# A change to a kernel

A Trainium2 kernel in raw Bass. Each change is traced through the code before it is run; then its result is given, and at the end why.

## The inputs

The reference program's inputs, by name, type and shape:

~~~text
x: float32 [16, 256, 256]
ctx_1024: float32 [16, 256, 256]
mask_BxS2_if1: int32 [16, 256]
L0_attn_w_qkv: float32 [768, 256]
L0_attn_w_proj: float32 [256, 256]
L0_attn_q_norm_w: float32 [16]
L0_attn_k_norm_w: float32 [16]
L0_xattn_Wq: float32 [256, 256]
L0_xattn_Wk: float32 [256, 256]
L0_xattn_Wv: float32 [256, 256]
L0_xattn_Wo: float32 [256, 256]
L0_ffn_routing_token: float32 [256]
L0_ffn_gamma_l: float32 [256]
L0_ffn_w1_l: float32 [128, 256]
L0_ffn_b1_l: float32 [128]
L0_ffn_w2_l: float32 [256, 128]
L0_ffn_b2_l: float32 [256]
L0_ffn_gamma_h: float32 [256]
L0_ffn_w1_h: float32 [1024, 256]
L0_ffn_b1_h: float32 [1024]
L0_ffn_w2_h: float32 [256, 1024]
L0_ffn_b2_h: float32 [256]
~~~

## The kernel

This version passes the check below. Parts that the changes do not touch are left out, as marked.

~~~python
from contextlib import ExitStack
import numpy as np
import concourse.bass as bass
from concourse import mybir
B, T, D, H = 16, 256, 256, 16
HD = D // H
P = 128
TT = T // P
C = D // P
HC = P // HD
TERMS_Q = (0, 0, 0, 1, 1, 2)
TERMS_K = (0, 1, 2, 0, 1, 0)
# ... lines 13 to 18 left out
HG = 4
NG = H // HG
NB = T // VW
PG = NG // C
# ... lines 23 to 26 left out
def build(nc, io):
# ... lines 28 to 31 left out
    with ctx:
        def sb(name, shape, dt=f32):
            return ctx.enter_context(nc.sbuf_tensor(name, shape, dt))
        def sem(name):
            return ctx.enter_context(nc.semaphore(name))
# ... lines 37 to 52 left out
        maski = sb("maski", [B, T], i32); maskf = sb("maskf", [B, T]); maskb = sb("maskb", [B, T], bf16)
        xT = sb("xT", [P, C, T]); xTp = [sb(f"xT{part}", [P, C, T], f32r) for part in ("high", "low")]
        ctxT = sb("ctxT", [P, C, T]); ctxp = [sb(f"ctx{part}", [P, C, T], f32r) for part in ("high", "low")]
        x1T = sb("x1T", [P, C, T])
        xnh = sb("xnh", [P, C, T], f32r); xnl = sb("xnl", [P, C, T], f32r)
        x0 = sb("x0", [P, TT, D]); x1c = sb("x1c", [P, TT, D])
        y = [None, sb("y1", [P, TT, D]), sb("y2", [P, TT, D]), sb("y3", [P, TT, D])]
        st = [None] + [sb(f"st{a}", [P, TT, 6]) for a in (1, 2, 3)]
        mv = [None] + [sb(f"mv{a}", [P, TT, 2]) for a in (1, 2, 3)]
        rstd = [None] + [sb(f"rstd{a}", [P, TT]) for a in (1, 2, 3)]
        ve = [None] + [sb(f"ve{a}", [P, TT]) for a in (1, 2, 3)]
        nmean3 = sb("nmean3", [P, TT])
        xo = [None, sb("x1", [P, TT, D]), sb("x2", [P, TT, D]), sb("x3", [P, TT, D])]
        sq = sb("sq", [P, TT, 2 * D]); ss = sb("ss", [P, TT, 2 * H]); rr = sb("rr", [P, TT, 2 * H]); ms = sb("ms", [P, TT, 2 * H]); nt = sb("nt", [P, TT, 2 * H])
        qn = sb("qn", [P, TT, 2 * D]); rot = sq; qc = sb("qc", [P, TT, 2 * D]); qr = sb("qr", [P, TT, 2 * D])
        xn = sb("xn", [P, TT, D])
        part2 = sb("part2", [P, TT]); ss2 = sb("ss2", [P, TT])
        x2b = sb("x2b", [P, TT, D]); rr2 = sb("rr2", [P, TT]); ssm = sb("ssm", [P, TT])
        warm = sb("warm", [P, 1])
        minus_half = sb("minus_half", [P, TT])
        nat = [None] + [[sb(f"nat{a}{s}", [P, 3, C * T], bf16) for s in "qk"] for a in (1, 2)]
        rest = sb("rest", [P, C * T])
        stk = [None] + [[sb(f"stk{a}{s}", [K_ALL, H, T], bf16) for s in "qk"] for a in (1, 2)]
        va1 = [sb(f"va1{n}", [P, TT, H, VW]) for n in "ab"]; va2 = sb("va2", [P, TT, H, VW])
        mx3 = sb("mx3", [P, H, 3])
        mx2 = sb("mx2", [P, TT, H])
        nm = [None] + [sb(f"nm{a}", [P, TT, H]) for a in (1, 2)]
        nr = [None] + [sb(f"nr{a}", [P, TT, H]) for a in (1, 2)]
# ... lines 81 to 87 stand in the diff
        g = sb("g", [P, FCH, T])
        b2 = y[3]
        staged = pr[:, :, :].rearrange("p h t -> p (h t)")
        wqk1raw = staged[:, 0:2 * C * D].rearrange("p (c n) -> p c n", c=C)
        wv1raw = staged[:, 2 * C * D:3 * C * D].rearrange("p (c n) -> p c n", c=C)
        wk2raw, wv2raw = [staged[:, n * C * D:(n + 1) * C * D].rearrange("p (c n) -> p c n", c=C) for n in (3, 4)]
        w1raw = g[:, :, :].rearrange("p j t -> p (j t)").rearrange("p (c n) -> p c n", c=C)
        kb = nc.dram_tensor("kb", [B, T], bf16)
        bank = [ctx.enter_context(nc.psum_tensor(f"bank{i}", [P, 512], f32)) for i in range(8)]
        bankb = [bk[:, :].bitcast(bf16) for bk in bank]
        OT_BANK, FFN_BANK = 3, 4
        QK1_BANK, V_BANK = (4, 7), (None, 5, 7)
        X1T_BANK, XNT_BANK = 6, 7
        MAX_BANK = (None, 3, 7)
        PROJ_BANK = (None, 6, 7)
        SPLIT_BANK = (None, (5, 6), (6, 5))
        HIDDEN_BANK = (4, 3)
        def two(name):
            return [None, sem(name + "1"), sem(name + "2")]
        s_xhigh = sem("xT_high_ready"); s_xlow = sem("xT_low_ready"); s_whalf = sem("self_weights_halved"); s_chalf = sem("cross_weights_halved"); s_chigh = sem("ctx_high_ready"); s_clow = sem("ctx_low_ready")
        s_wqk1 = sem("wqk1_loaded"); s_wself = sem("self_weights_loaded"); s_wcross = sem("cross_weights_loaded"); s_wffn = sem("ffn_weights_loaded")
        s_const = sem("consts_ready"); s_mask = sem("keybias_step"); s_rows = sem("fixed_rows_ready")
        s_table = sem("rope_table_step"); s_scaled = sem("ffn_weights_scaled"); s_halved = sem("w1_high_ready"); s_w1 = sem("w1_halves_ready"); s_xnhigh = sem("xn_high_ready")
        s_kb = sem("keybias_stored"); s_pool = sem("pool_step")
        s_xT = sem("xT_loaded"); s_ctxT = sem("ctxT_loaded"); s_x0 = sem("x0_loaded")
        s_qk1 = sem("qk1_ready"); s_sq = sem("squares_ready"); s_ss = sem("dve_ss");
        s_qn = sem("qn_ready"); s_rot = sem("pool_rot"); s_rope = sem("rope_ready")
        s_v = two("v_ready"); s_va = two("va_ready")
        s_nat = two("nat_ready"); s_hi = two("hi_ready"); s_rest = two("dve_rest"); s_mid = two("dve_mid")
        s_split = two("split_ready"); s_stk = two("stack_loaded")
# ... lines 118 to 124 stand in the diff
        s_bn = [None] + [sem(f"dve_bn{a}") for a in (1, 2, 3)]
        s_mv = [None] + [sem(f"dve_mv{a}") for a in (1, 2, 3)]
        s_rs = [None] + [sem(f"dve_rs{a}") for a in (1, 2, 3)]
        s_ve = [None] + [sem(f"var{a}_ready") for a in (1, 2, 3)]
        s_x = [None] + [sem(f"x{a}_ready") for a in (1, 2, 3)]
        s_nm3 = sem("negated_mean3_ready"); s_x1t = sem("x1T_ready"); s_x1T = sem("x1T_copied")
        s_p2 = sem("dve_part2"); s_ss2 = sem("dve_ss2"); s_sc2 = sem("scale2_ready"); s_ssm = sem("ssm_ready"); s_xn = sem("xn_ready")
        s_xnt = sem("xnT_ready"); s_xnT = sem("xnT_low_ready"); s_x2b = sem("x2b_ready"); s_x1c = sem("x1c_ready"); s_new = sem("dve_newton")
        s_h = sem("hidden_ready"); s_g = sem("gelu_ready"); s_out = sem("out_stored"); s_warm = sem("exp_table_loaded")
        def wait(eng, s, value):
            if isinstance(value, int) and value <= 0:
                return
            eng.wait_ge(s, value)
        def wait_apart(eng, *waits):
            for s, value in waits:
                wait(eng, s, value)
        def tokens(dram, b):
            return dram[bass.ds(b, 1)].rearrange("o (t p) d -> p (o t) d", p=P)
        def dims(dram, b):
            return dram[bass.ds(b, 1)].rearrange("o (c p) t -> p (o c) t", p=P)
        def first(b):
            return isinstance(b, int) and b == 0
        def starting(b):
            return b == 0
        def live(b):
            return not isinstance(b, int) or 0 <= b < B
# ... lines 151 to 153 left out
        turns = [turn for i in range(B + 1) for turn in (("S", 1, i), ("S", 2, i - 1), ("T", 1, i), ("T", 2, i - 1))
                 if 0 <= turn[2] < B]
        RING = (0, 1, 2)
        def ring_bank(kind, a, b, h):
            return bank[RING[(H * turns.index((kind, a, b)) + h) % len(RING)]]
# ... lines 159 to 198 left out
        def _(sp):
# ... lines 200 to 217 left out
            def stacks(a, b):
                if a == 2 and (first(b) or b == B - 1):
                    sp.wait_ge(s_st[1], H * (b + 1))
                elif a == 2 or b > 1:
                    sp.wait_ge(s_st[a], H * b)
                if a == 2:
                    if first(b):
                        sp.wait_ge(s_rows, 3)
                    load(stack_of(2, b)[1][ROW_BIAS:ROW_BIAS + 1, :, :],
                         kb.ap()[bass.ds(b, 1), :].rearrange("o (h t) -> o h t", h=1).to_broadcast([1, H, T]), s_stk[2])
# ... lines 228 to 230 left out
            def maxima(a, b):
                sp.wait_ge(s_mT[a], b + 1)
                load(stack_of(a, b)[0][ROW_MAX:ROW_MAX + 3, :, :], mT[a][:, :], s_ml[a])
            def step(i):
# ... lines 235 to 240 left out
                if live(s):
                    maxima(1, s)
                if live(c):
                    maxima(2, c)
# ... lines 245 to 258 left out
        def _(pe):
# ... lines 260 to 276 left out
            def four_transposes(k, src):
                for c in range(C):
                    for t in range(TT):
                        last = nc.tensor.transpose(bank[k][:, c * T + t * P:c * T + (t + 1) * P],
                                                   src[:, t, c * P:(c + 1) * P], idf[:, :])
                return last
            def qk1(b, t):
# ... lines 284 to 289 left out
                elif t == 1 and live(b - 3):
                    pe.wait_ge(s_mT[2], b - 2)
                halves_proj(bank[QK1_BANK[t]][:, :], xTp, t, wqk1, 2 if first(b) else 0).then_inc(s_qk1, 1)
            def v1(b):
# ... lines 294 to 297 left out
                elif live(b - 1):
                    pe.wait_ge(s_rest[1], 2 * (b - 1) + 1)
                for t in range(TT):
                    last = halves_proj(bank[V_BANK[1]][:, t * D:(t + 1) * D], xTp, t, wv1)
# ... lines 302 to 305 left out
            def k2(b):
# ... lines 307 to 311 left out
                elif live(b - 1):
                    pe.wait_ge(s_rest[2], 2 * (b - 1) + 1)
                for m in range(C):
                    out = bank[SPLIT_BANK[2][1]][:, m * T:(m + 1) * T]
# ... lines 316 to 319 left out
            def v2(b):
                if live(b - 1):
                    pe.wait_ge(s_y[2], b)
                elif live(b + 2):
                    pe.wait_ge(s_qn, TT * (b + 3))
                for t in range(TT):
                    last = halves_proj(bank[V_BANK[2]][:, t * D:(t + 1) * D], ctxp, t, wv2)
                last.then_inc(s_v[2], 1)
            def q2(b):
                pe.wait_ge(s_x1T, b + 1)
                for c in range(C):
                    last = dim_proj(bank[SPLIT_BANK[2][0]][:, c * T:(c + 1) * T], wq2, c * P, x1T)
                last.then_inc(s_nat[2], 1)
            def transpose_xn(b):
                pe.wait_ge(s_xn, TT * (b + 1))
                if live(b + 1):
                    pe.wait_ge(s_mT[2], b + 2)
                four_transposes(XNT_BANK, xn).then_inc(s_xnt, 1)
            def hidden(b, j):
                if j == 0:
                    if first(b):
                        pe.wait_ge(s_w1, 1)
                    pe.wait_ge(s_xnT, b + 1)
                    if live(b + 4):
                        pe.wait_ge(s_qn, TT * (b + 4) + 1)
                    else:
# ... lines 346 to 352 stand in the diff
                    pe.wait_ge(s_g, FCH * b + j - 1)
                out = bank[HIDDEN_BANK[j % 2]][:, 0:T]
                products = [(w, x, c) for w, x in ((w1h, xnh), (w1h, xnl), (w1l, xnh)) for c in range(C)]
                for n, (w, x, c) in enumerate(products):
                    last = mm(out, w[:, c, j * P:(j + 1) * P], x[:, c, :], n == 0, n == len(products) - 1)
                last.then_inc(s_h, 1)
            def transpose_qk1(b):
                pe.wait_ge(s_rope, TT * (b + 1))
                pe.wait_ge(s_va[1], b + 1)
                four_transposes(SPLIT_BANK[1][0], qr[:, :, 0:D]).then_inc(s_nat[1], 1)
                if live(b - 2):
                    pe.wait_ge(s_rest[2], 2 * (b - 1))
                wait(pe, s_rest[1], 2 * b)
                four_transposes(SPLIT_BANK[1][1], qr[:, :, D:2 * D]).then_inc(s_nat[1], 1)
            def scores(a, b, h):
                if h == 0:
                    if a == 1 and b <= 1:
                        pe.wait_ge(s_rows, 3 * (b + 1))
                    pe.wait_ge(s_stk[a], 16 * NSTK[a] * (b + 1))
                wait_ring(pe, "S", a, b, h)
                out = ring_bank("S", a, b, h)
                q, kk = stack_of(a, b)
                on_pe = a in MASKED_ON_PE
                if on_pe:
                    blocks = out[:, 0:3 * P].rearrange("p (k t) -> p k t", k=3)
                    mm(blocks[:, 0:3:2, :], idb[:, :], cmaskb[:, :, :], True, False, True)
                mm(out[:, 0:P], q[0:K_MAX, h, 0:P], kk[0:K_MAX, h, 0:P], not on_pe, not on_pe, True)
                mm(out[:, P:3 * P], q[0:K_MAX, h, P:T], kk[0:K_MAX, h, :], not on_pe, True, True)\
                    .then_inc(s_s[a], 1)
            def transpose_max(a, b):
                pe.wait_ge(s_mp[a], b + 1)
                if a == 2:
                    pe.wait_ge(s_va[2], b + 1)
                else:
# ... lines 387 to 394 stand in the diff
            def scores_t(a, b, h):
                if h == 0:
                    pe.wait_ge(s_ml[a], 16 * (b + 1))
                wait_ring(pe, "T", a, b, h)
                out = ring_bank("T", a, b, h)
                q, kk = stack_of(a, b)
                mm(out[:, 0:T], kk[0:K_ALL, h, 0:P], q[0:K_ALL, h, :], True, True)
                mm(out[:, T:3 * P], kk[0:K_ALL, h, P:T], q[0:K_ALL, h, P:T], True, True).then_inc(s_st[a], 1)
            def values(a, b, gr):
                pe.wait_ge(s_prob[a], H * b + HG * (gr + 1))
                if gr == 0:
                    pe.wait_ge(s_va[a], b + 1)
# ... lines 407 to 417 stand in the diff
                        h = HG * gr + j
                        out = bank[OT_BANK][VW * j:VW * (j + 1), :]
                        if key == 0:
                            mm(out[:, 0:T], v[:, 0, h, :], pr[:, h % (2 * HG), 0:T], True, False, True)
                        else:
                            last = mm(out[:, P:T], v[:, 1, h, :], pr[:, h % (2 * HG), T:3 * P], False, True, True)
                last.then_inc(s_pv[a], 1)
            def out_proj(a, b):
                if first(b):
                    pe.wait_ge(s_wcross, 16 * N_CROSS)
                if a == 1:
                    if live(b + 1):
                        pe.wait_ge(s_rest[1], 2 * (b + 2))
                    else:
                        pe.wait_ge(s_rest[2], 2 * b)
                else:
                    if live(b + 3):
                        pe.wait_ge(s_qn, TT * (b + 4))
                    else:
                        wait(pe, s_xnT, b)
                pe.wait_ge(s_onT[a], C * (b + 1))
                for t in range(TT):
                    last = tok_proj(bank[PROJ_BANK[a]][:, t * D:(t + 1) * D], onT[a], t, (None, wo1, wo2)[a], 0, D)
                last.then_inc(s_o[a], 1)
            def ffn_out(b, t, j):
                if t == 0 and j == 0:
                    pe.wait_ge(s_g, FCH * (b + 1))
                last = mm(bank[FFN_BANK][:, t * D:(t + 1) * D], g[:, j, t * P:(t + 1) * P], w2[:, j, :],
# ... lines 446 to 454 left out
            def step(i):
# ... lines 456 to 461 left out
                if live(f):
                    add(OUT2_AT[0], values, 2, f, NG - 1)
# ... lines 464 to 493 left out
                if live(s):
                    for gr in range(NG - 1):
                        add(HG * gr + VALUES_AFTER, values, 1, s, gr)
                phase((lambda h: scores_t(1, s, h)) if live(s) else None, others)
                others = {}
                if live(s):
                    add(K2_AT, k2, s)
                    add(OUT1_AT[0], values, 1, s, NG - 1)
                if live(i + 2) and not first(i + 1):
                    add(QK1_AT[0], qk1, i + 2, 0)
                if live(i + 2) and not first(i + 1):
                    add(QK1_AT[1], qk1, i + 2, 1)
                if live(s):
                    add(OUT1_AT[1], out_proj, 1, s)
                if live(i + 2):
                    add(V1_AT, v1, i + 2)
                if live(c):
                    for gr in range(NG - 1):
                        add(HG * gr + VALUES_AFTER, values, 2, c, gr)
                phase((lambda h: scores_t(2, c, h)) if live(c) else None, others)
            pe.wait_ge(s_whalf, 1)
            pe.wait_ge(s_const, 1)
            iterations(step)
        @block.scalar
        def _(act):
            def copy(out, in_):
                return nc.scalar.activation(out, in_, ACT.Copy)
            def copy_v(a, b):
                act.wait_ge(s_v[a], b + 1)
                wait(act, s_pv[a], NG * (b - 1) if a == 1 else NG * b)
                copy(values_of(a, b)[:, :, :, 0:HD], bank[V_BANK[a]][:, :].rearrange("p (t h d) -> p t h d", t=TT, h=H))\
# ... lines 525 to 542 stand in the diff
                copy_dims(x1T, X1T_BANK).then_inc(s_x1T, 1)
            def copy_xn(b):
                act.wait_ge(s_xnt, b + 1)
                wait(act, s_h, FCH * b)
                copy_dims(xnh, XNT_BANK).then_inc(s_xnhigh, 1)
            def high_ctx(b):
                act.wait_ge(s_ctxT, 16 * (b + 1))
                wait(act, s_v[2], b)
                copy(ctxp[0][:, :, :], ctxT[:, :, :]).then_inc(s_chigh, 1)
            def high_x(b):
                act.wait_ge(s_xT, 16 * (b + 1))
                wait(act, s_v[1], b)
                copy(xTp[0][:, :, :], xT[:, :, :]).then_inc(s_xhigh, 1)
            def exponential(a, b, h):
                act.wait_ge(s_st[a], H * b + h + 1)
                if h >= 2 * HG:
                    act.wait_ge(s_pv[a], NG * b + h // HG - 1)
                elif a == 1:
                    wait(act, s_pv[2], NG * (b - 1) - 2 + h // HG + 1)
                    wait(act, s_pv[1], NG * b)
                elif live(b + 1):
                    act.wait_ge(s_pv[1], NG * (b + 1) + 3 + h // HG)
                else:
                    act.wait_ge(s_pv[2], NG * (b - 1) + 3 + h // HG)
                nc.scalar.activation(pr[:, h % (2 * HG), :], ring_bank("T", a, b, h)[:, 0:3 * P], ACT.Exp, scale=HD ** -0.5)\
                    .then_inc(s_exp[a], 1)
            def gelu(b, j):
                act.wait_ge(s_h, FCH * b + j + 1)
                if j == 0:
                    if first(b):
                        act.wait_ge(s_wffn, 16 * N_FFN)
                        act.wait_ge(s_w1, 1)
                    wait(act, s_o[3], b)
                nc.scalar.activation(g[:, j, :], bank[HIDDEN_BANK[j % 2]][:, 0:T], ACT.Gelu, bias=b1[:, j:j + 1])\
                    .then_inc(s_g, 1)
            def load_ffn():
                load(w1raw[:, :, 0:LIGHT * P], io["w1h"].rearrange(chunks, p=P), s_wffn)
                load(w1raw[:, :, LIGHT * P:FCH * P], io["w1l"].rearrange(chunks, p=P), s_wffn)
                load(w2[:, 0:LIGHT, :], io["w2h"].rearrange(chunks, p=P), s_wffn)
                load(w2[:, LIGHT, :], io["w2l"], s_wffn)
                load(b1[:, 0:LIGHT], io["b1h"], s_wffn)
                load(b1[:, LIGHT:FCH], io["b1l"], s_wffn)
                load(gam[:, :, :], io["gam"], s_wffn)
# ... lines 586 to 598 stand in the diff
                        gelu(l, j)
                wait(act, s_warm, i + 2)
                nc.scalar.activation(warm[:, :], minus_half[:, 0:1], ACT.Exp).then_inc(s_warm, 1)
                if first(i + 1):
                    high_x(i + 2)
                if live(i + 1):
                    high_part(1, i + 1, 0, 0)
                    high_part(1, i + 1, 1, 1)
                if first(i + 1):
                    stack_keys(i + 1, 0)
                    squares(i + 2, 0)
                    squares(i + 2, 1)
                    stack_keys(i + 1, 1)
                    stack_keys(i + 1, 2)
                if live(c):
                    copy_v(2, c)
                if live(i + 2) and not first(i + 1):
                    high_x(i + 2)
                if live(s):
# ... lines 618 to 642 stand in the diff
                if first(i + 1):
                    act.wait_ge(s_stk[1], 16 * NSTK[1])
                    load_ffn()
            def squares(b, t):
                act.wait_ge(s_qk1, TT * b + t + 1)
                wait(act, s_ss, TT * b)
                wait(act, s_rope, TT * b)
                nc.scalar.activation(sq[:, t, :], bank[QK1_BANK[t]][:, :], ACT.Square).then_inc(s_sq, 1)
            def high_part(a, b, s, nth):
                act.wait_ge(s_nat[a], 2 * b + nth + 1)
                wait(act, s_stk[a], 16 * NSTK[a] * b)
                copy(nat[a][s][:, 0, :], bank[SPLIT_BANK[a][s]][:, :]).then_inc(s_hi[a], 1)
            def load(dst, src, s):
                act.dma_start(dst, src).then_inc(s, 16)
            def stack_keys(b, part):
                act.wait_ge((s_hi, s_mid, s_split)[part][1], 2 * b + 2)
                for r in range(len(TERMS_K)):
                    if TERMS_K[r] == part:
                        load(stack_of(1, b)[1][r * HD:(r + 1) * HD, :, :], nat[1][1][:, part, :], s_stk[1])
            chunks = "(c p) n -> p c n"
            for w, name in ((wk2raw, "wk2"), (wv2raw, "wv2"), (wo1, "wo1"), (wq2, "wq2"), (wo2, "wo2")):
                load(w[:, :, :], io[name].rearrange(chunks, p=P), s_wcross)
            act.wait_ge(s_const, 1)
            iterations(step)
        @block.vector
        def _(dve):
            V = nc.vector
            def take_rest(a, b, s, nth):
# ... lines 671 to 674 left out
                elif a == 1:
                    wait(dve, s_split[2], 2 * (b - 1))
                elif live(b + 1):
# ... lines 678 to 680 left out
                V.tensor_tensor(rest[:, :], bank[SPLIT_BANK[a][s]][:, :], n[:, 0, :], ALU.subtract)\
# ... lines 682 to 692 left out
            def maxima(a, b, between):
                for h in range(H):
                    if h in between:
                        between[h]()
                    scored = ring_bank("S", a, b, h)
                    dve.wait_ge(s_s[a], H * b + h + 1)
                    if a in MASKED_ON_PE:
                        V.tensor_reduce(mx3[:, h, :], scored[:, 0:3 * P].rearrange("p (k t) -> p k t", k=3),
                                        AX.X, ALU.max, negate=True).then_inc(s_mx[a], 1)
                        continue
                    for t, lo, hi in ((0, 0, P), (1, P, 3 * P)):
                        masked = scored[:, lo:hi]
                        last = V.tensor_tensor_reduce(out=masked, in0=masked, in1=cm[:, 2 * P - (hi - lo):2 * P],
                                                      scale=1.0, scalar=-3e38, op0=ALU.add, op1=ALU.max,
                                                      accum_out=mx2[:, t, h:h + 1])
                    last.then_inc(s_mx[a], 1)
            def max_parts(a, b):
                dve.wait_ge(s_mx[a], H * (b + 1))
                if a in MASKED_ON_PE:
                    V.tensor_copy(nm[a][:, 0, :], mx3[:, :, 0])
                    V.tensor_tensor(nm[a][:, 1, :], mx3[:, :, 1], mx3[:, :, 2], ALU.min).then_inc(s_nm[a], 1)
                else:
                    V.tensor_scalar(nm[a][:, :, :], mx2[:, :, :], -1.0, None, ALU.mult).then_inc(s_nm[a], 1)
                dve.wait_ge(s_nm[a], 4 * b + 1)
                wait(dve, s_mt[a], b)
                V.tensor_copy(mp[a][:, :, 0, :], nm[a][:, :, :]).then_inc(s_nm[a], 1)
                dve.wait_ge(s_nm[a], 4 * b + 2)
                V.tensor_tensor(nr[a][:, :, :], nm[a][:, :, :], mp[a][:, :, 0, :], ALU.subtract).then_inc(s_nm[a], 1)
                dve.wait_ge(s_nm[a], 4 * b + 3)
                V.tensor_copy(mp[a][:, :, 1, :], nr[a][:, :, :]).then_inc(s_nm[a], 1)
                dve.wait_ge(s_nm[a], 4 * b + 4)
                V.tensor_tensor(mp[a][:, :, 2, :], nr[a][:, :, :], mp[a][:, :, 1, :], ALU.subtract).then_inc(s_mp[a], 1)
            def max_t(a, b):
# ... lines 726 to 735 stand in the diff
                elif a == 1 and live(b - 1):
                    dve.wait_ge(s_on[1], n - C)
                    dve.wait_ge(s_onT[1], n - C)
                elif a == 2 and live(b + 1):
                    dve.wait_ge(s_on[1], n + C)
                    dve.wait_ge(s_onT[1], n + C)
# ... lines 742 to 750 stand in the diff
                V.tensor_tensor(on[:, pair, :].rearrange("p (k g d) -> p g k d", g=PG, d=HD), o[:, :, :, 0:HD],
                                rden[a][:, groups, :].rearrange("p g (k o) -> p g k o", o=1)
                                .to_broadcast([P, PG, NB, HD]), ALU.mult).then_inc(s_on[a], 1)
                dve.wait_ge(s_on[a], n)
                wait(dve, s_o[a], b)
                V.transpose(onT[a][:, pair, :], on[:, pair, :]).then_inc(s_onT[a], 1)
            def add_residual(a, b, k, resid):
                dve.wait_ge(s_o[a], b + 1)
                wait(dve, s_x[a], TT * b)
                V.tensor_tensor(y[a][:, :, :], bank[k][:, :].rearrange("p (t d) -> p t d", t=TT), resid[:, :, :], ALU.add)\
                    .then_inc(s_y[a], 1)
            def statistics(a, b):
                dve.wait_ge(s_y[a], b + 1)
                for t in range(TT):
                    V.bn_stats(st[a][:, t, :], y[a][:, t, :]).then_inc(s_bn[a], 1)
                wait(dve, s_rs[a], b)
                if a == 2:
                    wait(dve, s_p2, b)
                for t in range(TT):
                    dve.wait_ge(s_bn[a], TT * b + t + 1)
                    V.bn_aggr(mv[a][:, t, :], st[a][:, t, :]).then_inc(s_mv[a], 1)
            def layer_norm(a, b):
                dve.wait_ge(s_rs[a], b + 1)
                if a == 1:
                    wait(dve, s_x1t, b)
                    wait(dve, s_x1c, b)
                elif a == 2:
# ... lines 778 to 813 left out
            def scale_qk(b, t):
                dve.wait_ge(s_new, NEWTON * (b + 1))
                wait(dve, s_rope, TT * b)
                V.tensor_tensor(qn[:, t, :].rearrange("p (h d) -> p h d", d=HD),
                                bank[QK1_BANK[t]][:, :].rearrange("p (h d) -> p h d", d=HD),
                                rr[:, t, :].rearrange("p (h o) -> p h o", o=1).to_broadcast([P, 2 * H, HD]),
                                ALU.mult).then_inc(s_qn, 1)
            def scale_w1():
                dve.wait_ge(s_wffn, 16 * N_FFN)
                for c in range(C):
                    for which, lo, hi in ((0, 0, LIGHT * P), (1, LIGHT * P, FCH * P)):
                        w = w1raw[:, c, lo:hi]
                        V.tensor_scalar(w, w, gam[:, which, c:c + 1], None, ALU.mult)\
                            .then_inc(s_scaled, 1)
                V.tensor_tensor(b2sum[:, :], b2[:, 0, :], b2[:, 1, :], ALU.add).then_inc(s_scaled, 1)
                dve.wait_ge(s_scaled, N_SCALED)
                V.tensor_copy(w1h[:, :, :], w1raw).then_inc(s_halved, 1)
                dve.wait_ge(s_halved, 1)
                V.tensor_tensor(w1l[:, :, :], w1raw, w1h[:, :, :].bitcast(f32), ALU.subtract).then_inc(s_w1, 1)
            def low_xn(b):
                dve.wait_ge(s_xnhigh, b + 1)
                wait(dve, s_h, FCH * b)
                V.tensor_tensor(xnl[:, :, :], bank[XNT_BANK][:, :].rearrange("p (c t) -> p c t", c=C),
                                xnh[:, :, :].bitcast(f32), ALU.subtract).then_inc(s_xnT, 1)
            def step(i):
                s, c, f, l = i, i - 1, i - 2, i - 3
                def scaled(t):
                    if live(i + 1) and not first(i):
# ... lines 842 to 858 stand in the diff
                    rotate(dve, V, i + 1)
                def residual_cross():
                    if live(f):
                        dve.wait_ge(s_x1c, f + 1)
                        add_residual(2, f, PROJ_BANK[2], x1c)
                def max_rows():
                    if live(s):
                        max_t(1, s)
                def statistics_cross():
                    if live(f):
                        statistics(2, f)
                if live(c):
                    maxima(2, c, {RESID2_AT: residual_cross, MAXT_AT: max_rows, STAT2_AT: statistics_cross})
                    max_parts(2, c)
                else:
                    residual_cross()
                    max_rows()
                    statistics_cross()
                if live(f):
                    layer_norm(2, f)
                if live(c):
# ... lines 880 to 889 stand in the diff
                    low_xn(f)
                if live(l):
                    dve.wait_ge(s_x2b, l + 1)
                    add_residual(3, l, FFN_BANK, x2b)
# ... lines 894 to 900 stand in the diff
                    layer_norm(3, l)
                if live(i + 2):
                    roots_qk(i + 2)
                if live(s):
# ... lines 905 to 910 stand in the diff
                    layer_norm(1, s)
                if live(i + 2):
# ... lines 913 to 918 stand in the diff
                    scale_qk(i + 2, 1)
                    halve_cross()
            def halves(raw, parts, count):
                V.tensor_copy(parts[0][:, :, :], raw).then_inc(s_whalf, 1)
                dve.wait_ge(s_whalf, count + 1)
                V.tensor_tensor(parts[1][:, :, :], raw, parts[0][:, :, :].bitcast(f32), ALU.subtract).then_inc(s_whalf, 1)
            def halve_cross():
                dve.wait_ge(s_wcross, 16 * N_CROSS)
                for n, (w, raw) in enumerate(((wk2, wk2raw), (wv2, wv2raw))):
                    V.tensor_copy(w[0][:, :, :], raw).then_inc(s_chalf, 1)
                    dve.wait_ge(s_chalf, 2 * n + 1)
                    V.tensor_tensor(w[1][:, :, :], raw, w[0][:, :, :].bitcast(f32), ALU.subtract).then_inc(s_chalf, 1)
            dve.wait_ge(s_wqk1, 16)
            halves(wqk1raw, wqk1, 0)
            dve.wait_ge(s_kb, 16)
            V.tensor_copy(maskf[:, :], maski[:, :]).then_inc(s_mask, 1)
            dve.wait_ge(s_mask, 1)
            V.tensor_scalar(maskf[:, :], maskf[:, :], 0.0, None, ALU.is_equal).then_inc(s_mask, 1)
            dve.wait_ge(s_mask, 2)
            V.tensor_scalar(maskb[:, :], maskf[:, :], BIG, None, ALU.mult).then_inc(s_mask, 1)
            dve.wait_ge(s_wself, 16 * N_SELF)
            halves(wv1raw, wv1, 2)
            for t in range(TT):
                for s in range(2):
                    for half in range(2):
                        d = slice(half * h2, (half + 1) * h2)
# ... lines 945 to 950 left out
        def _(pool):
# ... lines 952 to 992 left out
            def mask_probs(a, b, between):
                for h in range(H):
# ... lines 995 to 997 left out
                    slot = pr[:, h % (2 * HG), :].rearrange("p (k t) -> p k t", t=P)[:, 0:3:2, :]
# ... lines 999 to 1048 left out
            for m in (idf, idb):
                G.memset(m[:, :], 0.0).then_inc(s_pool, 1)
            G.memset(minus_half[:, :], -0.5)
            G.memset(cmaskb[:, :, :], 0.0)
            G.memset(cmask[:, :, :], 0.0).then_inc(s_pool, 1)
            for v in (*va1, va2):
                G.memset(v[:, :, :, :], 0.0).then_inc(s_pool, 1)
            pool.wait_ge(s_pool, 6)
            for m in (idf, idb):
                G.affine_select(out=m[:, :], in_=m[:, :], compare_op=ALU.not_equal, fill=1.0, base=0,
                                pattern=[[-1, P]], channel_multiplier=1)
            for diag, n in ((cmask[:, 1, :], 1), (cmaskb[:, :, :], 2)):
                G.affine_select(out=diag, in_=diag, compare_op=ALU.is_ge, fill=BIG, base=0,
                                pattern=[[0, 2], [-1, P]][2 - n:], channel_multiplier=1)
            for v in (*va1, va2):
                last = G.memset(v[:, :, :, HD:HD + 1], 1.0)
            last.then_inc(s_const, 1)
            iterations(step)
MASKED_ON_PE = (1, 2)
VALUES_AFTER = 7
X1T_AT, OUT2_AT, Q2_AT = 1, (3, 11), 4
HIDDEN_AT = (6, 6, 8, 8, 11, 11, 14, 14, 16)
QKT_AT, MAX1_AT, V2_AT = 2, 4, 6
FFN0_AT = (3, 5, 7, 8, 9, 10, 11, 12, 13)
MAX2_AT, XNT_AT = 5, 12
# ... lines 1074 to 1081 stand in the diff
N_SELF, N_CROSS, N_FFN = 3, 5, 8
N_SCALED = 2 * C + 1
def kernel(**inputs):
    import numpy as _np
    import concourse.bacc as _bacc
    from concourse import mybir as _mybir
    from concourse.bass_utils import run_bass_kernel_spmd as _run
    a = {k: _np.asarray(v) for k, v in inputs.items()}
    half = HD // 2
    freqs = _np.float32(32.0) ** (-_np.arange(0, HD, 2, dtype=_np.float32) / _np.float32(HD))
    angle = _np.arange(T, dtype=_np.float32)[:, None] * freqs[None, :].astype(_np.float32)
    def by_pairs(w):
        return w.reshape(D, HC, C, HD).transpose(0, 2, 3, 1).reshape(D, D)
    def by_blocks(w):
        return w.reshape(C, PG, HG, HD, D).transpose(0, 2, 1, 3, 4).reshape(D, D)
    arrays = {
        "x": a["x"], "xT": a["x"].transpose(0, 2, 1), "ctxT": a["ctx_1024"].transpose(0, 2, 1),
        "mask": a["mask_BxS2_if1"],
        "wqk1": a["L0_attn_w_qkv"][:2 * D].T, "wv1": a["L0_attn_w_qkv"][2 * D:].T, "wo1": by_blocks(a["L0_attn_w_proj"].T),
        "wq2": by_pairs(a["L0_xattn_Wq"]), "wk2": by_pairs(a["L0_xattn_Wk"]), "wv2": a["L0_xattn_Wv"], "wo2": by_blocks(a["L0_xattn_Wo"]),
        "w1h": a["L0_ffn_w1_h"].T, "w1l": a["L0_ffn_w1_l"].T, "w2h": a["L0_ffn_w2_h"].T, "w2l": a["L0_ffn_w2_l"].T,
        "b1h": a["L0_ffn_b1_h"].reshape(FCH - 1, P).T, "b1l": a["L0_ffn_b1_l"].reshape(1, P).T,
        "gam": _np.stack([a["L0_ffn_gamma_h"].reshape(C, P), a["L0_ffn_gamma_l"].reshape(C, P)]).transpose(2, 0, 1),
        "b2": _np.stack([a["L0_ffn_b2_h"], a["L0_ffn_b2_l"]]),
        "nw": _np.stack([a["L0_attn_q_norm_w"], a["L0_attn_k_norm_w"]]),
# ... lines 1107 to 1114 left out
    io["out"] = nc.dram_tensor("out_x", (B, T, D), _mybir.dt.float32, kind="ExternalOutput").ap()
# ... lines 1116 to 1118 left out
~~~

## The check

Each version is built for the chip and then run in the instruction-level simulator with its race detector on. The run must end, and the outputs must be finite and agree with the reference within bounds. A version can fail by a data race, a semaphore race, a deadlock, NaN or inf, wrong values, a read of memory that it has not written, or a refusal by the build. The simulator fills memory that was never written with NaN and refuses most reads of bytes that still belong to an earlier tile.

## Change 1, to the kernel above

~~~diff
--- before.py
+++ after.py
@@ -81,7 +81,7 @@
         mp = [None] + [sb(f"mp{a}", [P, TT, 3, H], bf16) for a in (1, 2)]
         mT = [None] + [sb(f"mT{a}", [3 * H, T], bf16) for a in (1, 2)]
         pr = sb("pr", [P, 2 * HG, 3 * P])
-        oT = sb("oT", [P, NG, T]); tok = sb("tok", [P, NG, T])
+        tok = sb("tok", [P, NG, T])
         rden = [None] + [sb(f"rden{a}", [P, NG, NB]) for a in (1, 2)]
         on = sb("on", [P, C, T])
         onT = [None] + [sb(f"onT{a}", [P, C, T]) for a in (1, 2)]
@@ -118,7 +118,7 @@
         s_s = two("scores_ready"); s_mx = two("max_ready"); s_nm = two("dve_nm"); s_mp = two("maxparts_ready")
         s_mt = two("maxT_ready"); s_mT = two("maxT_copied"); s_ml = two("max_loaded")
         s_st = two("scoresT_ready"); s_exp = two("exp_ready"); s_prob = two("probs_ready")
-        s_pv = two("out_ready"); s_oT = two("outT_copied"); s_tok = two("outtok_ready")
+        s_pv = two("out_ready"); s_tok = two("outtok_ready")
         s_rd = two("dve_rden"); s_on = two("on_ready"); s_onT = two("onT_ready")
         s_o = [None, sem("proj1_ready"), sem("proj2_ready"), sem("ffn_ready")]
         s_y = [None] + [sem(f"dve_y{a}") for a in (1, 2, 3)]
@@ -346,7 +346,7 @@
                         wait(pe, s_y[3], b)
                 elif j == 1:
                     if live(b + 1):
-                        pe.wait_ge(s_oT[2], NG * (b + 2))
+                        pe.wait_ge(s_tok[2], NG * (b + 2))
                     else:
                         wait(pe, s_g, FCH * b)
                 else:
@@ -387,8 +387,8 @@
                     if live(b - 3):
                         pe.wait_ge(s_g, FCH * (b - 3) + LIGHT)
                     if live(b - 2):
-                        pe.wait_ge(s_oT[2], NG * (b - 1))
-                    wait(pe, s_oT[1], NG * b)
+                        pe.wait_ge(s_tok[2], NG * (b - 1))
+                    wait(pe, s_tok[1], NG * b)
                 for t in range(TT):
                     last = nc.tensor.transpose(bankb[MAX_BANK[a]][0:3 * H, t * P:(t + 1) * P], mp[a][:, t, :, :], idb[:, :])
                 last.then_inc(s_mt[a], 1)
@@ -407,11 +407,11 @@
                     if a == 1:
                         pe.wait_ge(s_mT[1], b + 1)
                     elif live(b + 1):
-                        pe.wait_ge(s_oT[1], NG * (b + 2))
+                        pe.wait_ge(s_tok[1], NG * (b + 2))
                     elif live(b - 2):
                         pe.wait_ge(s_g, FCH * (b - 1))
                 else:
-                    pe.wait_ge(s_oT[a], NG * b + gr)
+                    pe.wait_ge(s_tok[a], NG * b + gr)
                 v = values_of(a, b)
                 for key in range(2):
                     for j in range(HG):
@@ -525,18 +525,6 @@
                     .then_inc(s_va[a], 1)
             def copy_dims(dst, k):
                 return copy(dst[:, :, :], bank[k][:, :].rearrange("p (c t) -> p c t", c=C))
-            def copy_group(a, b, gr):
-                act.wait_ge(s_pv[a], NG * b + gr + 1)
-                pair = gr // PG
-                if a == 1 and live(b - 2):
-                    act.wait_ge(s_tok[2], C * (b - 2) + pair + 1)
-                elif a == 1 and live(b - 1):
-                    act.wait_ge(s_tok[1], C * (b - 1) + pair + 1)
-                elif a == 2 and live(b + 1):
-                    act.wait_ge(s_tok[1], C * (b + 1) + pair + 1)
-                elif a == 2:
-                    act.wait_ge(s_tok[2], C * (b - 1) + pair + 1)
-                copy(oT[:, gr, :], bank[OT_BANK][:, 0:T]).then_inc(s_oT[a], 1)
             def copy_x1(b):
                 act.wait_ge(s_x1t, b + 1)
                 wait(act, s_nat[2], 2 * b)
@@ -586,13 +574,8 @@
                 load(b2[:, :, :], io["b2"].rearrange("(o s) d -> o s d", o=1).to_broadcast([P, 2, D]), s_wffn)
             def step(i):
                 s, c, f, l = i, i - 1, i - 2, i - 3
-                if live(f):
-                    copy_group(2, f, NG - 2)
                 if live(c):
                     copy_x1(c)
-                if live(f):
-                    copy_group(2, f, NG - 1)
-                if live(c):
                     high_part(2, c, 0, 1)
                 for j in range(FCH):
                     if live(l):
@@ -618,25 +601,17 @@
                     high_ctx(s)
                 for h in range(H):
                     if live(s):
-                        if h % HG == 0 and h >= 2 * HG:
-                            copy_group(1, s, h // HG - 2)
                         exponential(1, s, h)
                     if h == COPY_XN_AT and live(f):
                         copy_xn(f)
                 for h in range(H):
                     if live(s):
-                        if h == COPY1_AT[0]:
-                            copy_group(1, s, NG - 2)
-                        if h == COPY1_AT[1]:
+                        if h == HIGH2_AT:
                             high_part(2, s, 1, 0)
-                        if h == COPY1_AT[2]:
-                            copy_group(1, s, NG - 1)
                     for t in range(TT):
                         if h == SQ_AT[t] and live(i + 2) and not first(i + 1):
                             squares(i + 2, t)
                     if live(c):
-                        if h % HG == 0 and h >= 2 * HG:
-                            copy_group(2, c, h // HG - 2)
                         exponential(2, c, h)
                     if h == COPY_V1_AT and live(i + 2):
                         copy_v(1, i + 2)
@@ -726,10 +701,9 @@
                 dve.wait_ge(s_mt[a], b + 1)
                 wait(dve, s_ml[a], 16 * b)
                 V.tensor_copy(mT[a][:, :], bankb[MAX_BANK[a]][0:3 * H, 0:T]).then_inc(s_mT[a], 1)
-            def normalise_pair(a, b, pair):
-                n = C * b + pair + 1
-                groups = slice(PG * pair, PG * (pair + 1))
-                dve.wait_ge(s_oT[a], NG * b + PG * (pair + 1))
+            def blocks(a, b, gr):
+                n = C * b + gr // PG + 1
+                dve.wait_ge(s_pv[a], NG * b + gr + 1)
                 if a == 1 and live(b - 2):
                     dve.wait_ge(s_on[2], n - 2 * C)
                     dve.wait_ge(s_onT[2], n - 2 * C)
@@ -742,9 +716,11 @@
                 elif a == 2:
                     dve.wait_ge(s_on[2], n - C)
                     dve.wait_ge(s_onT[2], n - C)
-                V.transpose(tok[:, groups, :].rearrange("p g t -> p (g t)"),
-                            oT[:, groups, :].rearrange("p g t -> p (g t)")).then_inc(s_tok[a], 1)
-                dve.wait_ge(s_tok[a], n)
+                V.transpose(tok[:, gr, :], bank[OT_BANK][:, 0:T]).then_inc(s_tok[a], 1)
+            def normalise_pair(a, b, pair):
+                n = C * b + pair + 1
+                groups = slice(PG * pair, PG * (pair + 1))
+                dve.wait_ge(s_tok[a], NG * b + PG * (pair + 1))
                 o = tok[:, groups, :].rearrange("p g (k w) -> p g k w", w=VW)
                 V.reciprocal(rden[a][:, groups, :], o[:, :, :, HD]).then_inc(s_rd[a], 1)
                 dve.wait_ge(s_rd[a], n)
@@ -842,17 +818,22 @@
                         scale_qk(i + 1, t)
                 def normalise_cross():
                     if live(f):
+                        blocks(2, f, 3)
                         normalise_pair(2, f, 1)
+                def blocks_cross():
+                    if live(f):
+                        blocks(2, f, 2)
                 def split_cross_q():
                     if live(c):
                         split(2, c, 0, 1)
                 if live(s):
-                    maxima(1, s, {QN_AT[0]: lambda: scaled(0), QN_AT[1]: lambda: scaled(1),
+                    maxima(1, s, {BLOCKS2_AT: blocks_cross, QN_AT[0]: lambda: scaled(0), QN_AT[1]: lambda: scaled(1),
                                   NORM2_AT: normalise_cross, SPLITQ_AT: split_cross_q})
                     max_parts(1, s)
                 else:
                     scaled(0)
                     scaled(1)
+                    blocks_cross()
                     split_cross_q()
                     normalise_cross()
                 if starting(i + 1):
@@ -880,10 +861,14 @@
                     max_t(2, c)
                 if live(i + 1):
                     split(1, i + 1, 0, 0)
+                if live(s):
+                    blocks(1, s, 0)
                 if live(f):
                     scale2(f)
                 if live(i + 1):
                     split(1, i + 1, 1, 1)
+                if live(s):
+                    blocks(1, s, 1)
                 if first(i):
                     scale_w1()
                 if live(f):
@@ -894,7 +879,9 @@
                     statistics(3, l)
                 if live(s):
                     normalise_pair(1, s, 0)
+                    blocks(1, s, 2)
                     take_rest(2, s, 1, 0)
+                    blocks(1, s, 3)
                     normalise_pair(1, s, 1)
                     split_rest(2, s, 1, 0)
                 if l == B - 1:
@@ -905,6 +892,8 @@
                     dve.wait_ge(s_x0, 16 * (s + 1))
                     add_residual(1, s, PROJ_BANK[1], x0)
                     statistics(1, s)
+                if live(c):
+                    blocks(2, c, 0)
                 if live(i + 2):
                     newton(i + 2, 0)
                 if live(s):
@@ -913,6 +902,7 @@
                     newton(i + 2, 1)
                     newton(i + 2, 2)
                 if live(c):
+                    blocks(2, c, 1)
                     normalise_pair(2, c, 0)
                 if first(i + 1):
                     scale_qk(i + 2, 0)
@@ -1074,8 +1064,8 @@
 FFN1_AT = (0, 1, 2, 3, 4, 6, 8, 9, 10)
 K2_AT, OUT1_AT, QK1_AT, V1_AT = 1, (3, 9), (3, 9), 13
 COPY_XN_AT, COPY_V1_AT = 13, 15
-COPY1_AT, SQ_AT = (0, 3, 3), (5, 10)
-QN_AT, NORM2_AT, SPLITQ_AT, RESID2_AT, MAXT_AT, STAT2_AT = (1, 2), 5, 6, 1, 3, 6
+HIGH2_AT, SQ_AT = 3, (5, 10)
+BLOCKS2_AT, QN_AT, NORM2_AT, SPLITQ_AT, RESID2_AT, MAXT_AT, STAT2_AT = 0, (1, 2), 5, 6, 1, 3, 6
 RSTD3_AT, RSTD1_AT = 3, 13
 NSTK = (None, 2 * len(TERMS_Q), 2 * len(TERMS_Q) + 1)
 NEWTON = 3 + 3 * 3
~~~

### Trace

**Step 1. The hunks in order.**
- Buffers: `oT` is removed and `tok` stays [P, NG, T].
- Semaphores: `s_oT` is removed.
- `hidden`, j == 1: waits on `s_tok[2]` in place of `s_oT[2]`.
- `transpose_max(1)`: both `s_oT` waits become `s_tok`.
- `values`: the gr == 0 wait for a == 2 and the gr > 0 wait become `s_tok`.
- ScalarE: `copy_group` and its calls go. `HIGH2_AT` = 3 replaces `COPY1_AT[1]`.
- VectorE: a new `blocks` transposes bank 3 straight into `tok`. `s_tok` now counts NG = 4 per batch instead of C = 2. `normalise_pair` waits on that count.
- VectorE `step`: eight `blocks` calls are placed. `BLOCKS2_AT` = 0.

**Step 2. Is the new operand legal and the result the same?** `V.transpose(tok[:, gr, :], bank[OT_BANK][:, 0:T])` reads fp32 PSUM and writes fp32 SBUF, [128, 256] on both sides, with one PSUM input. The Trainium skill's PSUM page allows VectorE any-dtype reads at element alignment. The VectorE transpose works on 32×32 blocks, so one 256-wide call per group gives the same blocks as one 512-wide call per pair did. All bytes are written first: `out[:, 0:T]` for j = 0..3 covers the four row strips by key 0, and key 1 adds to `P:T`.

**Step 3. Can a matmul overwrite bank 3 under the transpose?** `blocks(a,b,gr)` waits `s_pv[a]` ≥ 4b+gr+1. The next group waits `s_tok[a], NG * b + gr`. For b = 5, gr = 2 that is 22, reached by `blocks(a,5,1)`. The increment sits on the transpose itself, so it fires at completion. The last matmul's single increment covers the group, since the TensorE page has matmuls complete in program order. The group handover is ordered.

**Step 4. Other users of bank 3: `HIDDEN_BANK[1]` and `MAX_BANK[1]`.**
- `hidden(l,1)` in step i has l = i-3 and waits `s_tok[2]` ≥ 4(l+2), which is every group of cross f = l+1. For l = 14 that is 64, met by `blocks(2,15,3)` in step 17.
- For l = 15 it waits `s_g`, but j == 0 already waited `s_xnT` ≥ 16. `low_xn(15)` follows `normalise_pair(2,15,1)` on VectorE, which waited `s_tok[2]` ≥ 64.
- `transpose_max(1,b)` waits 4(b-1) for cross b-2 and 4b for self b-1, the last two attention users, plus gelu through `LIGHT`.
- `values(2,b,0)` waits `s_tok[1]` ≥ 4(b+2), self b+1 complete. For b = 15 it waits `s_g` ≥ 126, gelu of batch 13, whose `hidden` followed cross 14.

These counts are all the old `s_oT` counts, and `s_tok` now rises at the same rate.

**Step 5. Is `tok` reused too early?** VectorE order in step i is (2,f) groups 2 and 3, (1,s) groups 0 to 3, then (2,c) groups 0 and 1.
- `blocks(1,5,0)`: n = 11, waits `s_on[2]` ≥ 7, which is cross 3 pair 0, the last reader of tok[0].
- `blocks(1,1,0)`: b-2 is not live, so `s_on[1]` ≥ 1, self 0 pair 0.
- `blocks(2,4,0)`: n = 9, waits `s_on[1]` ≥ 11, self 5 pair 0.
- `blocks(2,15,2)`: n = 32, waits `s_on[2]` ≥ 30, cross 14 pair 1.

The paired `s_onT` waits protect `on`. They now stand in `blocks`, which precedes its `normalise_pair` on the same queue. The reciprocal waits `s_tok` ≥ 4b+2(pair+1), both groups of its pair, so the read after write has its semaphore.

**Step 6. Deadlock in the self half?** VectorE now gates the value matmuls, so the queues are walked.
- `values(1,s,1)` at T1 position 11 needs `blocks(1,s,0)`. In front of that stand `max_t(2,c)`, fed by `transpose_max(2)`, and `split(1,i+1,0,0)`, fed by `high_part` issued before the exponentials. `blocks(1,s,0)` needs `values(1,s,0)` at position 7.
- `values(1,s,2)` at 15 needs `blocks(1,s,1)`, after `scale2(f)` and the second split. `transpose_xn` at 12 wants `xn` from `scale2`, which does not need group 2.
- `low_xn` and the FFN residual come after `blocks(1,s,1)`, so `copy_xn` at exponential 13 is not held by them.
- `values(1,s,3)` at T2 position 3 needs `blocks(1,s,2)`, which precedes `take_rest(2,s,1,0)`. That waits for `high_part(2,s,1,0)` at ScalarE position 3, needing exponentials (2,c,0..2), which need `s_pv[1]` ≥ 4s+3: group 2, already out.

No cycle appears here. The body of `scale2` and the Pool's placement of its roots are left out.

**Step 7. Deadlock in the cross half?** `values(2,c,1)` at position 11 needs `blocks(2,c,0)`, behind `roots_qk(i+2)` and `add_residual(1,s)`.
- The roots follow `squares(i+2,1)` at ScalarE position 10, which needs exponentials to 9. Those need only `values(2,c,0)` at position 7.
- The residual needs `out_proj(1,s)` at PE position 9, earlier than 11.
- `blocks(2,c,1)` comes after `layer_norm(1,s)`, which needs the self deviation. If `RSTD1_AT` = 13 means the cross masking loop, Pool must pass head 12, so exponential 12 needs `s_pv[2]` ≥ 4c+2, given by `values(2,c,1)`. That needed only `blocks(2,c,0)`, which stands before `layer_norm(1,s)`. This is the tightest loop, and the split placement of the two calls opens it.
- `values(2,c,2)` at 15 then follows `blocks(2,c,1)`.

**Step 8. Across the step edge.** `blocks(2,f,2)` runs at head 0 of `maxima(1,i)`, before any score wait, and needs `values(2,f,2)` from the prior step. PE then passes `values(2,f,3)` at 3. VectorE at head 5 has used scores 0..4 and finds group 3. `hidden(l,1)` at 6 follows. In steps 16 and 17 the else branch puts `blocks_cross()` before `split_cross_q()`; the latter needs `q2` at PE position 4, after `values(2,f,3)` at 3, which needs group 2 only.

**Step 9. What did the removed ScalarE copies order for others?** The waits on `s_oT` also implied ScalarE progress. The printed consumers carry their own waits: `q2` on `s_x1T`, `transpose_qk1` on `s_va[1]`, `copy_v` and `exponential` on `s_pv`, `low_xn` on `s_xnhigh`. The PE lines for `transpose_x1` and part of `qk1` are left out, so nothing is claimed there.

**Step 10. Weighing.** Counts, bank handovers and slot reuse agree on first, middle and last trips, and space shrinks. The riskiest new access is VectorE's read of bank 3, closed by `pe.wait_ge(s_tok[a], NG * b + gr)`. The remaining doubt is a queue cycle through unprinted Pool lines. The forecast is a pass.

Verdict before the run: it passes the check (chance of passing: 85 in 100).

### Result

The version passed the check. It also gave the right result on a Trainium2 chip.

## Why change 1 passed

A near version deadlocked:

~~~text
DeadlockException: Deadlock detected!
simulate(): machine quiescent with 42 timeline(s) still parked — deadlock:
  core 0 I-11352: parked on SemWait { wait: SyncWait { sync_type: semaphore, id: 134, ant_name: Some("nat_ready2"), wait_mode: sem_ge_imm, wait_value: Some(32), wait_reg: None }, receive_overhead_ns: 4 }
  core 0 I-15649: parked on SemWait { wait: SyncWait { sync_type: semaphore, id: 136, ant_name: Some("hi_ready2"), wait_mode: sem_ge_imm, wait_value: Some(32), wait_reg: None }, receive_overhead_ns: 11 }
[cut]
~~~

From that version to this one:

~~~diff
--- before.py
+++ after.py
@@ -834,6 +834,6 @@
                     scaled(0)
                     scaled(1)
+                    blocks_cross()
                     split_cross_q()
-                    blocks_cross()
                     normalise_cross()
                 if starting(i + 1):
~~~

The place where this most easily breaks is step 16, where `live(s)` fails and VectorE takes the else branch. There f = 14 and c = 15.

`blocks_cross()` stands before `split_cross_q()`. It runs `blocks(2, 14, 2)`, raising `s_tok[2]` to 4·14 + 3 = 59. PE's `values(2, 14, 3)` waits for exactly that: `pe.wait_ge(s_tok[a], NG * b + gr)`. Only behind it on PE, by `OUT2_AT` = (3, 11) and `Q2_AT` = 4, comes `q2(15)`, whose increment completes `s_nat[2]` at 32. The printed `Q2_AT` gives that place; the call itself is left out.

In the near version `split_cross_q()` came first. The message shows one timeline parked on `nat_ready2` at 32, which fits `high_part(2, 15, 0, 1)` on ScalarE (2·15 + 1 + 1). Another is parked on `hi_ready2` at 32, which is likely the `split(2, 15, 0, 1)` on VectorE. VectorE then never reaches `blocks_cross()`, so 59 is never met, PE never issues `q2(15)`, and both waits last for ever. PE's own wait lies in the cut part of the message.

The deciding rule comes from the code, with the skill's strict FIFO for VectorE and ScalarE queues: work that releases an instruction in a queue must stand ahead of a wait whose producer is queued behind that instruction.

The trace in hindsight. The forecast was right. Step 8 decided it: it set `blocks_cross()` before `split_cross_q()` in the else branch and chained `q2` behind `values(2,f,3)`, which needs group 2 only. That is the very order the near version lacked. The "only" in step 7 is too strong: while `live(b + 1)` holds, exponentials (2,c,4..7) also wait for `s_pv[1]` ≥ 4s+4, given by `values(1,s,3)` at PE position 3, ahead of position 7, so the order still holds. Recounted: 22 for `values(1,5,2)`, 64 for `hidden(14,1)`, 126 = 9·14, and `s_on` 7, 1, 11 and 30 in step 5. Steps 6, 7 and 9 rested partly on left-out Pool, `scale2` and PE lines, and step 8 on the constant for `q2`. The pass settles the open doubt about a queue cycle; the reported chip result agrees.

To carry over. When work moves from one engine to another that also waits on a third, walk the tail iterations' else branch too: the moved call must precede any wait whose producer is queued behind it.
